# A change to a kernel

A Trainium2 kernel in raw Bass. Each change is traced through the code before it is run; then its result is given, and at the end why.

## The inputs

The reference program's inputs, by name, type and shape:

~~~text
L0_attn_x: float32 [4, 1024, 128]
L0_attn_w_q: float32 [128, 1024]
L0_attn_w_k: float32 [128, 1024]
L0_attn_w_v: float32 [128, 1024]
L0_attn_w_proj: float32 [1024, 128]
L0_attn_b_proj: float32 [128]
L0_attn_ln_gamma: float32 [128]
L0_attn_ln_beta: float32 [128]
L0_ffn_gate_w: float32 [32, 128]
L0_ffn_gate_bias: float32 [32]
L0_ffn_w_gate: float32 [32, 64, 128]
L0_ffn_w_up: float32 [32, 64, 128]
L0_ffn_w_down: float32 [32, 128, 64]
L0_ffn_sh_gate: float32 [128, 128]
L0_ffn_sh_up: float32 [128, 128]
L0_ffn_sh_down: float32 [128, 128]
L1_attn_W_qkv: float32 [128, 384]
L1_attn_b_qkv: float32 [384]
L1_attn_W_out: float32 [128, 128]
L1_attn_b_out: float32 [128]
L1_ffn_Wg: float32 [128, 8]
L1_ffn_bg: float32 [8]
L1_ffn_W1: float32 [8, 128, 512]
L1_ffn_b1: float32 [8, 512]
L1_ffn_W2: float32 [8, 512, 128]
L1_ffn_b2: float32 [8, 128]
L1_ffn_gamma: float32 [128]
L1_ffn_beta: float32 [128]
L2_attn_A_real: float32 [128]
L2_attn_A_imag: float32 [128]
L2_attn_B_real: float32 [128]
L2_attn_B_imag: float32 [128]
L2_attn_C_real: float32 [128]
L2_attn_C_imag: float32 [128]
L2_attn_D: float32 [128]
L2_ffn_w_router: float32 [128, 8]
L2_ffn_b_router: float32 [8]
L2_ffn_w1: float32 [8, 128, 512]
L2_ffn_b1: float32 [8, 512]
L2_ffn_w2: float32 [8, 512, 128]
L2_ffn_b2: float32 [8, 128]
L3_attn_Wq: float32 [128, 256]
L3_attn_bq: float32 [256]
L3_attn_Wk: float32 [128, 256]
L3_attn_bk: float32 [256]
L3_attn_Wv: float32 [128, 256]
L3_attn_bv: float32 [256]
L3_attn_Wg: float32 [128, 256]
L3_attn_bg: float32 [256]
L3_attn_Wo: float32 [256, 128]
L3_attn_bo: float32 [128]
L3_ffn_index_b: int32 [256]
L3_ffn_index_t: int32 [256]
L3_ffn_sw1: float32 [64, 128]
L3_ffn_sb1: float32 [64]
L3_ffn_sw2: float32 [64, 128]
L3_ffn_sb2: float32 [64]
L3_ffn_sw3: float32 [128, 64]
L3_ffn_sb3: float32 [128]
L3_ffn_s_ln_g: float32 [64]
L3_ffn_s_ln_b: float32 [64]
L3_ffn_sg_w: float32 [1, 128]
L3_ffn_sg_b: float32 [1]
L3_ffn_eg_w: float32 [8, 128]
L3_ffn_eg_b: float32 [8]
L3_ffn_exp_bias: float32 [8]
L3_ffn_ew1: float32 [8, 64, 128]
L3_ffn_eb1: float32 [8, 64]
L3_ffn_ew2: float32 [8, 64, 128]
L3_ffn_eb2: float32 [8, 64]
L3_ffn_ew3: float32 [8, 128, 64]
L3_ffn_eb3: float32 [8, 128]
L3_ffn_sel_ln_g: float32 [64]
L3_ffn_sel_ln_b: float32 [64]
~~~

## The kernel

This version passes the check below. Parts that the changes do not touch are left out, as marked.

~~~python
import concourse.bass as bass
from concourse import mybir
from contextlib import ExitStack
F32 = mybir.dt.float32
F16 = mybir.dt.float16
BF16 = mybir.dt.bfloat16
I32 = mybir.dt.int32
U32 = mybir.dt.uint32
ALU = mybir.AluOpType
ACT = mybir.ActivationFunctionType
AX = mybir.AxisListType
P = 128
D = 128
BATCH, SEQ = 4, 1024
TOK = BATCH * SEQ
NT = TOK // P
CH = 512
NCH = TOK // CH
TPC = CH // P
DMA = 16
# ... lines 21 to 30 left out
    def sb(self, name, shape, dt=F32):
        return self.stack.enter_context(self.nc.sbuf_tensor(f"{self.name}_{name}", shape, dt))
    def ps(self, name, shape, dt=F32):
        return self.stack.enter_context(self.nc.psum_tensor(f"{self.name}_{name}", shape, dt))
    def sem(self, name):
        self.sems.append(self.nc.alloc_semaphore(f"{self.name}_{name}"))
        return self.sems[-1]
# ... lines 38 to 41 left out
        self.eng, self.sem, self.n = eng, sem, 0
# ... lines 43 to 50 left out
def make_identity(nc, ident):
    with Stage(nc, "ident") as st:
        cleared, made = st.sem("cleared"), st.sem("made")
# ... lines 54 to 61 left out
def layernorm_stage(nc, ident, x_d, x, xn, xnT):
    NG = 4
    GT = NT // NG
    with Stage(nc, "norm0") as st:
# ... lines 66 to 68 left out
        loaded = [st.sem(f"loaded{g}") for g in range(NG)]
# ... lines 70 to 77 left out
        def _(dve):
            link = Chain(dve, dve_step)
            for g in range(NG):
                c = slice(g * GT, (g + 1) * GT)
                dve.wait_ge(loaded[g], DMA)
                tiles = range(g * GT, (g + 1) * GT)
# ... lines 84 to 116 left out
def wide_attention_stage(nc, ident, xnT, w_q, w_k, w_v, o_d, scale_d, w_d):
# ... lines 118 to 122 left out
    KT = SEQ // P
    QT = qchunk // P
    UPC = QT * heads
    NC = SEQ // qchunk
    U = UPC * NC
    NI = BATCH * groups
    NPROB = 4
# ... lines 130 to 134 left out
    PARTS = ((0, 0), (0, 1), (1, 0))
# ... lines 136 to 139 left out
    with Stage(nc, "attn0") as st:
# ... lines 141 to 146 left out
        prob = st.sb("prob", [P, NPROB, SEQ])
        p_hi, p_lo = (st.sb(n, [P, 2, heads, KT, qchunk], F16) for n in ("p_hi", "p_lo"))
        nmax, sums = st.sb("nmax", [P, 2, U]), st.sb("sums", [P, 2, U])
# ... lines 150 to 155 left out
        score = st.ps("score", [P, 2, SEQ])
        turn = [st.ps(f"turn{n}", [P, KH, P]) for n in range(2)]
        acc = st.ps("acc", [P, CH])
# ... lines 159 to 179 left out
        def _(sp):
            def load_in(i, slot, split_w):
                b, g = i // groups % BATCH, i % groups
                for part in range(2):
                    sp.dma_start(xb[part][:, slot, :], x_all[part][:, bass.ds(b * SEQ, SEQ)]).then_inc(in_loaded[slot], DMA)
                    sp.dma_start(w[part][:, slot, :, :], split_w[part][:, :, bass.ds(g * P, P)]).then_inc(in_loaded[slot], DMA)
            def stack_k(i, slot):
                sp.wait_ge(lo_ready, 4 * i + 2)
                for h in range(heads):
                    for dst, src in zip(k, (hi, lo)):
                        for r in range(2):
                            sp.dma_start(dst[r * HD:(r + 1) * HD, slot, h, :], src[h * HD:(h + 1) * HD, 1, :]).then_inc(stacked[slot], DMA)
            def stack_q(i, slot):
                sp.wait_ge(lo_ready, 4 * i + 4)
                for h in range(heads):
                    for r, src in enumerate((hi, lo)):
                        sp.dma_start(q[r * HD:(r + 1) * HD, slot, h, :], src[h * HD:(h + 1) * HD, 0, :]).then_inc(stacked[slot], DMA)
            def store(i, c):
                s = c % 2
                sp.wait_ge(normed, NC * i + c + 1)
                b, g = i // groups, i % groups
                sp.dma_start(o_d[bass.ds(g, 1), :, bass.ds(b * SEQ + c * qchunk, qchunk)].rearrange("a r t -> (a r) t"), out[:, s, :]
                             ).then_inc(out_stored[s], DMA)
# ... lines 203 to 211 left out
            def body(i, slot, first, final):
# ... lines 213 to 215 left out
                if not final:
                    sp.wait_ge(made, 6 * (i + 1))
                    load_in(i + 2, slot, w_d)
                    if not first:
                        sp.wait_ge(scored, U * i)
# ... lines 221 to 226 left out
            for which, src in enumerate((w_q, w_k, w_v)):
                sp.dma_start(w_in[:, which, :], src).then_inc(w_loaded, DMA)
# ... lines 229 to 231 left out
            for part in range(2):
                sp.dma_start(w_d[part], w_all[part]).then_inc(w_stored, DMA)
# ... lines 234 to 243 left out
            for s in range(2):
                sp.wait_ge(out_stored[s], DMA * NC * NI // 2)
            sp.wait_ge(in_loaded[0], DMA * INS * (NI // 2 + 1))
        @block.tensor
        def _(pe):
            def scores(i, slot, u, first):
                if u == 0:
                    pe.wait_ge(stacked[slot], (i // 2 + 1) * STACKS * DMA)
                if not (first and u < 2):
                    pe.wait_ge(exped, U * i + u - 1)
                c, r = divmod(u, UPC)
                t, h = divmod(r, heads)
                qt = c * QT + t
                for half in range(SEQ // CH):
                    for n in range(NK):
                        last = nc.tensor.matmul(score[:, u % 2, half * CH:(half + 1) * CH],
                                                q[:, slot, h, qt * P:(qt + 1) * P],
                                                k[n][:, slot, h, half * CH:(half + 1) * CH], start=(n == 0), stop=(n == NK - 1))
                last.then_inc(scored, 1)
            def turn_unit(n, u, any_before):
                pe.wait_ge(exped, n + 1)
# ... lines 265 to 287 left out
            def weigh(g, slot, c, tiles, any_before):
                if tiles[0] == 0:
                    pe.wait_ge(split_lo, 2 * UPC * (g + 1))
                    if any_before:
                        pe.wait_ge(normed, g)
                for t in tiles:
                    for n, (vs, ps) in enumerate(((v_hi, p_hi), (v_hi, p_lo), (v_lo, p_hi))):
                        for h in range(heads):
                            last = nc.tensor.matmul(acc[h * HD:(h + 1) * HD, :], vs[:, slot, t, h * HD:(h + 1) * HD],
                                                    ps[:, c % 2, h, t, :], start=(t == 0 and n == 0), stop=(t == KT - 1 and n == 2))
                if tiles[-1] == KT - 1:
                    last.then_inc(weighed, 1)
# ... lines 300 to 345 left out
        def _(act):
            def split(g, c, n, u, any_used):
                t, h = divmod(u % UPC, heads)
                for half in range(2):
                    act.wait_ge(turned, 2 * n + half + 1)
                    if any_used and half == 0:
                        act.wait_ge(weighed, g - 1)
                    nc.scalar.activation(p_hi[:, c % 2, h, half * KH:(half + 1) * KH, t * P:(t + 1) * P], turn[half][:], ACT.Copy,
                                         scale=PROB_SCALE).then_inc(split_hi, 1)
            def body(i, slot, first, final):
                for u in range(U):
                    act.wait_ge(maxed, U * i + u + 1)
                    if not (first and u < NPROB):
                        act.wait_ge(turned, 2 * (U * i + u - NPROB + 1))
                    nc.scalar.activation(prob[:, u % NPROB, :], score[:, u % 2, :], ACT.Exp,
                                         bias=nmax[:, slot, u:u + 1], accum_out=sums[:, slot, u:u + 1]).then_inc(exped, 1)
# ... lines 362 to 366 left out
            def take(i, slot, what, half, any_before):
                n = list(PIECES.values()).index((what, half))
                act.wait_ge(made, 6 * i + n + 1)
                if what == "v":
                    if any_before and half == 0:
                        act.wait_ge(weighed, NC * (i - 1))
# ... lines 373 to 379 left out
            for n, (src, parts, scale) in enumerate(inputs()):
                if n == 1:
                    act.wait_ge(w_loaded, 3 * DMA)
                nc.scalar.activation(parts[0], src, ACT.Copy, scale=scale).then_inc(all_hi, 1)
# ... lines 384 to 388 left out
        def _(dve):
# ... lines 390 to 396 left out
            def maximum(i, slot, u):
                dve.wait_ge(scored, U * i + u + 1)
                nc.vector.tensor_reduce(nmax[:, slot, u:u + 1], score[:, u % 2, :], AX.X, ALU.max, negate=True).then_inc(maxed, 1)
            def invert(g, slot, c):
                dve.wait_ge(exped, UPC * (g + 1))
# ... lines 402 to 407 left out
            def normalise(i, c, any_before):
                g, s = NC * i + c, c % 2
                nth = NC // 2 * i + c // 2
                dve.wait_ge(weighed, g + 1)
# ... lines 412 to 416 left out
            def take_low(i, slot, what, half):
                n = list(PIECES.values()).index((what, half))
                if what == "v":
                    own = (slice(None), slot, slice(half * TPC, (half + 1) * TPC), slice(None))
                    dve.wait_ge(v_hi_ready, 2 * i + half + 1)
                    nc.vector.scalar_tensor_tensor(out=v_lo[own], in0=small[:].rearrange("p (t e) -> p t e", t=TPC), scalar=SCALE[what],
# ... lines 423 to 427 left out
                own = (slice(None), WHICH[what], slice(half * CH, (half + 1) * CH))
                nc.vector.scalar_tensor_tensor(out=lo[own], in0=small[:], scalar=SCALE[what], in1=hi[own],
                                               op0=ALU.mult, op1=ALU.subtract).then_inc(lo_ready, 1)
            def body(i, slot, first, final):
                if first:
                    maximum(i, slot, 0)
                for u in range(U):
                    if u + 1 < U:
                        maximum(i, slot, u + 1)
                    elif not final:
                        maximum(i + 1, 1 - slot, 0)
                    c, r = divmod(u, UPC)
# ... lines 440 to 443 left out
                    if not (first and u == 0):
                        last_c = (u - 1) // UPC
                        split(NC * i + last_c, last_c % NC, U * i + u - 1, (u - 1) % U, not (first and last_c < 2))
# ... lines 447 to 450 left out
            for n, (src, parts, scale) in enumerate(inputs()):
                dve.wait_ge(all_hi, n + 1)
                nc.vector.scalar_tensor_tensor(out=parts[1], in0=src, scalar=scale, in1=parts[0], op0=ALU.mult, op1=ALU.subtract
                                               ).then_inc(all_lo, 1)
            for what, half in PIECES.values():
                take_low(0, 0, what, half)
            iterations(dve, body)
            invert(G - 1, 1, NC - 1)
            normalise(NI - 1, NC - 2, True)
            split(G - 1, NC - 1, U * NI - 1, U - 1, True)
            inv_copy(G - 1, NC - 1)
            normalise(NI - 1, NC - 1, True)
# ... lines 463 to 509 stand in the diff
                body(2 * j + 1, 1, False, False)
                body(2 * j + 2, 0, False, False)
# ... lines 512 to 540 stand in the diff
                for n, dst in enumerate((o_d, l_d)):
                    for h in range(HG):
                        sp.dma_start(dst.rearrange("(g h r) t -> h g r t", h=HG, r=R)[
                                         h, bass.ds(g, 1), :, bass.ds(b * SEQ + half * CH, CH)].rearrange("a r t -> (a r) t"),
                                     out[h * COL + n * R:h * COL + (n + 1) * R, half, :]).then_inc(stored, DMA)
# ... lines 546 to 700 stand in the diff
def output_projection(nc, name, o_d, sums_d, scale, w, bias, residual, s, beside=None):
    KH = o_d.shape[0] // P
    with Stage(nc, name) as st:
        o = st.sb("o", [P, 2, KH, CH])
        wt = st.sb("wt", [P, KH, D])
        bias_b = st.sb("bias_b", [P, D])
        sums = st.sb("sums", [P, 2, KH, CH]) if sums_d is not None else None
        y = st.sb("y", [P, 2, TPC, D]) if residual else None
        acc = st.ps("acc", [P, 2, TPC, D])
# ... lines 710 to 725 left out
        def _(sp):
            if job:
                job.load(sp)
            sp.dma_start(wt[:], w.rearrange("(k p) d -> p k d", p=P)).then_inc(consts, DMA)
            sp.dma_start(bias_b[:], broadcast_rows(bias)).then_inc(consts, DMA)
            def load(i, slot, first):
                if not first:
                    sp.wait_ge(projected, i - 1)
                sp.dma_start(o[:, slot, :, :], o_d.rearrange("(k p) t -> p k t", p=P)[:, :, bass.ds(i * CH, CH)]
                             ).then_inc(o_loaded[slot], DMA)
                if sums_d is not None:
                    sp.dma_start(sums[:, slot, :, :], sums_d.rearrange("(k p) t -> p k t", p=P)[:, :, bass.ds(i * CH, CH)]
                                 ).then_inc(o_loaded[slot], DMA)
            iterations(sp, load)
# ... lines 740 to 780 left out
def combine_stage(nc, name, ident, x, s, s_norm, f_d, f_turned, f_norm, x_out, xn_d, xnT, weight_d=None, place_d=None):
    NG = 4
    GT = NT // NG
    wide = [P, GT, D]
    with Stage(nc, name) as st:
# ... lines 786 to 790 left out
        if picks:
# ... lines 792 to 794 left out
            gathered = [st.sem(f"gathered{g}") for g in range(NG)]
# ... lines 796 to 802 left out
        loaded = [st.sem(f"loaded{g}") for g in range(NG)]
        var_ready, std_ready, f_ready, gated, xn_ready, x_ready = (
            st.sem(n) for n in ("var_ready", "std_ready", "f_ready", "gated", "xn_ready", "x_ready"))
        turned, evacuated, stored = (st.sem(n) for n in ("turned", "evacuated", "stored"))
# ... lines 807 to 820 left out
        def _(sp):
# ... lines 822 to 829 left out
            for g in range(NG):
                if not picks and not f_turned:
                    sp.dma_start(f[:, grp(g), :], rows(f_d)[:, grp(g), :]).then_inc(loaded[g], DMA)
            for g in range(NG):
                if last_stage:
                    sp.wait_ge(x_ready, g + 1)
                    sp.dma_start(rows(x_out)[:, grp(g), :], x[:, grp(g), :]).then_inc(stored, DMA)
                elif xn_d is not None:
                    sp.wait_ge(xn_ready, g + 1)
                    sp.dma_start(rows(xn_d)[:, grp(g), :], s[:, grp(g), :]).then_inc(stored, DMA)
            if last_stage or xn_d is not None:
                sp.wait_ge(stored, DMA * NG)
        @block.vector
        def _(dve):
            link = Chain(dve, dve_step)
            roots = [0]
            def normalise(out, src, norm, eps):
# ... lines 847 to 852 left out
                nc.vector.tensor_scalar(var[:].unsqueeze(2), moments[:, :, 1:2], eps, None, ALU.add).then_inc(var_ready, 1)
# ... lines 854 to 866 left out
            def ahead(g):
                if not picks and not f_turned:
                    dve.wait_ge(loaded[g], DMA)
                if s_norm:
                    link(normalise(s[:, grp(g), :], s[:, grp(g), :], s_norm, s_norm[2]))
                if f_turned:
                    dve.wait_ge(f_tp, g + 1)
                    src = ftp[:]
                else:
                    src = f[:, grp(g), :]
# ... lines 877 to 887 left out
                if f_norm:
                    normalise(f[:, grp(g), :], src, f_norm, f_norm[2]).then_inc(f_ready, 1)
                elif f_turned:
                    nc.vector.tensor_copy(f[:, grp(g), :], src).then_inc(f_ready, 1)
# ... lines 892 to 926 left out
        def _(act):
# ... lines 928 to 932 left out
            def ahead(g):
# ... lines 934 to 938 left out
                else:
                    act.wait_ge(loaded[g], DMA)
# ... lines 941 to 952 left out
def grouped_routing_stage(nc, ident, xnT, w, bias, cT_d):
    E = 32
    PARTS = 3
    with Stage(nc, "route0") as st:
        wr, wT = st.sb("wr", [E, D]), st.sb("wT", [P, E])
        bias_b = st.sb("bias_b", [P, E])
        score, pick, tmp = (st.sb(n, [P, NT, E]) for n in ("score", "pick", "tmp"))
        comb = st.sb("comb", [P, NT, E])
        rest = st.sb("rest", [P, NT, E])
        parts = st.sb("parts", [P, NT, PARTS, E], BF16)
# ... lines 963 to 965 left out
        pair, pair2 = st.sb("pair", [P, NT, 8, 8]), st.sb("pair2", [P, NT, 8, 8])
        before = st.sb("before", [P, 8, 8])
# ... lines 968 to 973 left out
        consts, made, stored = (st.sem(n) for n in ("consts", "made", "stored"))
# ... lines 975 to 1071 left out
def gated_experts_stage(nc, ident, xnT, cT_d, weights, fT):
# ... lines 1073 to 1077 left out
    PARTS = ((0, 0), (0, 1), (1, 0))
    NX = 4
    with Stage(nc, "experts0") as st:
# ... lines 1081 to 1092 left out
        acc = st.ps("acc", [P, CH])
# ... lines 1094 to 1256 left out
class ExpertWeights:
    LOADS = 3
# ... lines 1259 to 1261 left out
        sb = lambda n, width: ctx.enter_context(nc.sbuf_tensor(f"{name}_{n}", [P, width], F32))
        self.w1, self.b1, self.w2 = (sb(n, E * F) for n in ("w1", "b1", "w2"))
    def load(self, sp, loaded):
        w1_d, b1_d, w2_d, _ = self.weights_d
        sp.dma_start(self.w1[:].rearrange("d (e f) -> d e f", e=w1_d.shape[0]), w1_d.rearrange("e d f -> d e f")).then_inc(loaded, DMA)
        sp.dma_start(self.b1[:], broadcast_rows(b1_d.rearrange("e f -> (e f)"))).then_inc(loaded, DMA)
        sp.dma_start(self.w2[:].rearrange("p (k d) -> p k d", d=D), w2_d.rearrange("e (k p) d -> p (e k) d", p=P)).then_inc(loaded, DMA)
class RowScatter:
# ... lines 1270 to 1273 left out
        self.loaded, self.sent, self.weights_in = st.sem("send_loaded"), st.sem("sent"), st.sem("weights_in")
    def load(self, sp):
        sp.dma_start(self.send[:], self.send_d[:]).then_inc(self.loaded, DMA)
        if self.held is None:
            sp.dma_start(self.rows[:], rows(self.xn_d)).then_inc(self.loaded, DMA)
        self.weights.load(sp, self.weights_in)
# ... lines 1280 to 1288 left out
class RowGather:
# ... lines 1290 to 1292 left out
        self.loaded, self.got = st.sem("place_loaded"), st.sem("got")
    def load(self, sp):
        sp.dma_start(self.place[:], self.place_d[:]).then_inc(self.loaded, DMA)
# ... lines 1296 to 1303 left out
def dispatch_stage(nc, name, kind, xnT, w, bias, blocks, xs_d, send_d, place_d, weight_d, expert_d):
# ... lines 1305 to 1310 left out
    with Stage(nc, name) as st:
# ... lines 1312 to 1314 left out
        score, shifted, mask, hot, weight, keep, rank, place, place2 = (
            st.sb(n, full) for n in ("score", "shifted", "mask", "hot", "weight", "keep", "rank", "place", "place2"))
        pair, pair2 = st.sb("pair", [P, NT, E, E]), st.sb("pair2", [P, NT, E, E])
        before = st.sb("before", [P, E, E])
# ... lines 1319 to 1323 left out
        slot, kept, send = (st.sb(n, [P, 2, NT]) for n in ("slot", "kept", "send"))
        wsel = st.sb("wsel", [P, 2, NT])
        send_i, slot_i = st.sb("send_i", [P, 2, NT], I32), st.sb("slot_i", [P, 2, NT], I32)
        first_i, first = st.sb("first_i", [P, blocks], I32), st.sb("first", [P, blocks])
# ... lines 1328 to 1333 left out
        (consts, made, zero_made, zeroed, logits, shifted_ready, exped, dve_step, mask_ready, counted, maps_ready, stored) = (st.sem(n) for n in names)
# ... lines 1335 to 1359 left out
        def _(pe):
            mm = nc.tensor.matmul
# ... lines 1362 to 1461 left out
def sorted_experts_stage(nc, name, ident, blocks, xs_d, expert_d, weights, y_d):
# ... lines 1463 to 1465 left out
    UNROLL = 4
    NL = blocks // UNROLL
    assert blocks % UNROLL == 0 and NL >= 3
    with Stage(nc, name) as st:
# ... lines 1470 to 1482 left out
        stored, loaded = st.sem("stored"), [st.sem(f"loaded{u}") for u in range(UNROLL)]
# ... lines 1484 to 1512 left out
        def _(pe):
            mm = nc.tensor.matmul
# ... lines 1515 to 1603 left out
def project_l1(nc, xnT, w_qkv, b_qkv, q_d, k_d, v_d):
    HEADS, HD, GROUP = 16, 8, 4
    with Stage(nc, "proj1") as st:
        w, b_col, bv_b = st.sb("w", [P, 3 * D]), st.sb("b_col", [P, 2]), st.sb("bv_b", [P, D])
        full, rest = st.sb("full", [P, 2, CH]), st.sb("rest", [P, 2, CH])
        part = [st.sb(f"part{n}", [P, 2, TOK], BF16) for n in range(3)]
        v = st.sb("v", [P, NT, D])
        ps = st.ps("ps", [P, 4, CH])
        consts, made, full_ready, step, parts_ready, v_ready, stored = (
# ... lines 1613 to 1794 left out
def linear_attention_stage(nc, ident, xnT, Wq, bq, Wk, bk, Wv, bv, Wg, bg, Wo, bo, s):
# ... lines 1796 to 1800 left out
    with Stage(nc, "linattn") as st:
# ... lines 1802 to 1810 left out
        sc, prob, probT = (st.sb(n, [P, BATCH, P]) for n in ("sc", "prob", "probT"))
        nmax, total = st.sb("nmax", [P, BATCH]), st.sb("total", [P, BATCH])
# ... lines 1813 to 1836 left out
        def _(sp):
            def load(n, slot):
                sp.dma_start(xc[:, slot, :, :], xnT.rearrange("d (b t) -> d b t", b=BATCH)[:, :, bass.ds(n % NCHUNK * P, P)]
                             ).then_inc(x_loaded[slot], DMA)
# ... lines 1841 to 1862 left out
        def _(pe):
            mm = nc.tensor.matmul
# ... lines 1865 to 1964 left out
        def _(dve):
# ... lines 1966 to 1976 left out
            def body(n, slot, first, final):
                link = Chain(dve, step)
                STEPS = 4
# ... lines 1980 to 2018 left out
def shared_ffn_stage(nc, ident, xnT, sw1, sb1, sw2, sb2, sw3, sb3, ln_g, ln_b, f_d):
    H = 64
    wide = [P, TPC, H]
    with Stage(nc, "shared") as st:
# ... lines 2023 to 2040 left out
        x_loaded, stored = [st.sem(f"x_loaded{s}") for s in range(2)], st.sem("stored")
# ... lines 2042 to 2073 left out
        def _(pe):
            mm = nc.tensor.matmul
# ... lines 2076 to 2103 left out
        def _(act):
# ... lines 2105 to 2110 left out
            def copy_out(i, slot):
                act.wait_ge(out_ready, i + 1)
                nc.scalar.activation(y[:, bass.ds(i * TPC, TPC), :], out[:, slot, :, :], ACT.Copy).then_inc(out_copied, 1)
# ... lines 2114 to 2126 left out
        def _(dve):
            V = nc.vector
            dve.wait_ge(consts, NCONST * DMA)
            def body(i, slot, first, final):
                STEPS = 9
# ... lines 2132 to 2148 left out
                V.tensor_tensor(zs, zs, beta[:].unsqueeze(1).to_broadcast(wide), ALU.add).then_inc(z_ready, 1)
            iterations(dve, body)
def routed_ffn_stage(nc, ident, xn_d, f_d, index_b, index_t, sg_w, sg_b, eg_w, eg_b, exp_bias, ew1, eb1, ew2, eb2, ew3, eb3,
                     ln_g, ln_b):
    M = index_b.shape[0] // P
# ... lines 2154 to 2156 left out
    with Stage(nc, "routed") as st:
        ib, it = st.sb("ib", [P, M], I32), st.sb("it", [P, M], I32)
        fb, ft, neg = (st.sb(n, [P, M]) for n in ("fb", "ft", "neg"))
        row = st.sb("row", [P, M], I32)
# ... lines 2161 to 2168 left out
        before = st.sb("before", [P, E, E])
# ... lines 2170 to 2172 left out
        pair, pair2 = st.sb("pair", [P, M, E, E]), st.sb("pair2", [P, M, E, E])
# ... lines 2174 to 2179 left out
        score = st.ps("score", [P, M, E + 1])
# ... lines 2181 to 2184 left out
        (consts, made, idx_loaded, row_ready, gathered, turned, copied, scored, sig_done, step, two_ready, two_done, projected,
         silu_done, var_ready, std_ready, z_ready, out_ready, old_loaded, new_ready, stored) = (st.sem(n) for n in names)
# ... lines 2187 to 2191 left out
        def _(sp):
            for m in range(M):
                for dst, src in ((ib, index_b), (it, index_t)):
                    sp.dma_start(dst[:, m:m + 1], column(src[m * P:(m + 1) * P])).then_inc(idx_loaded, DMA)
            for dst, src in ((raw[:, 0, :, :], ew1.rearrange("(k e) h d -> (e h) k d", e=2)),
# ... lines 2197 to 2202 left out
                sp.dma_start(dst, src).then_inc(consts, DMA)
        @block.gpsimd
        def _(pool):
# ... lines 2206 to 2216 left out
            for m in range(M):
                pool.indirect_dma_start(out=f_d[:, :], out_offset=at(m), in_=new[:, m, :], in_offset=None).then_inc(stored, DMA)
            pool.wait_ge(stored, DMA * M)
        @block.tensor
        def _(pe):
            mm = nc.tensor.matmul
# ... lines 2223 to 2242 left out
            last.then_inc(scored, 1)
# ... lines 2244 to 2264 left out
        def _(act):
# ... lines 2266 to 2271 left out
            act.wait_ge(scored, 1)
            nc.scalar.activation(sc[:], score[:], ACT.Sigmoid).then_inc(sig_done, 1)
# ... lines 2274 to 2276 left out
            nc.scalar.activation(two[:], two[:], ACT.Exp).then_inc(two_done, 1)
# ... lines 2278 to 2284 left out
        def _(dve):
# ... lines 2286 to 2294 left out
            V.tensor_copy(row[:], fb[:]).then_inc(row_ready, 1)
# ... lines 2296 to 2314 left out
            V.tensor_tensor(two[:], two[:], over(red[:].unsqueeze(2), [P, M, 2]), ALU.subtract).then_inc(two_ready, 1)
# ... lines 2316 to 2341 left out
def recurrent_block_kernel(nc, a, out):
    def scratch(name, shape, dt=F32):
        return nc.dram_tensor(name, shape, dt).ap()
    def inputs(prefix, names):
        return [a[prefix + n] for n in names.split()]
    xn = scratch("xn", [TOK, D])
    f = scratch("f", [TOK, D])
    cT = scratch("cT", [96, TOK], BF16)
    BLOCKS = 2 * TOK // P + 8
    sorted_x, sorted_y = scratch("sorted_x", [BLOCKS * P, D]), scratch("sorted_y", [BLOCKS * P, D])
    send, place = scratch("send", [P, 2, NT], I32), scratch("place", [P, 2, NT], I32)
    pick_weight, owner = scratch("pick_weight", [P, 2, NT]), scratch("owner", [1, BLOCKS], I32)
    with ExitStack() as ctx:
        ident = ctx.enter_context(nc.sbuf_tensor("identity", [P, P], F32))
# ... lines 2356 to 2365 left out
        o0 = scratch("o0", [8, P, TOK])
        wide_attention_stage(nc, ident, xnT, *inputs("L0_attn_", "w_q w_k w_v"), o0, scratch("inv0", [2, 8, P]),
                             scratch("w0", [2, P, 3, SEQ], F16))
        output_projection(nc, "out0", o0.rearrange("g r t -> (g r) t"), None, None, a["L0_attn_w_proj"], a["L0_attn_b_proj"], True, s)
        grouped_routing_stage(nc, ident, xnT, a["L0_ffn_gate_w"], a["L0_ffn_gate_bias"], cT)
        with ExitStack() as held:
            fT = held.enter_context(nc.sbuf_tensor("fT", [P, TOK], F32))
            gated_experts_stage(nc, ident, xnT, cT, inputs("L0_ffn_", "w_gate w_up w_down sh_gate sh_up sh_down"), fT)
            combine_stage(nc, "mix0", ident, x, s, (a["L0_attn_ln_gamma"], a["L0_attn_ln_beta"], 1e-6), fT, True, None, None, None, xnT)
        q1, k1 = scratch("q1", [3, P, TOK], BF16), scratch("k1", [3, P, TOK], BF16)
        v1, o1, sums1 = scratch("v1", [4, TOK, 32]), scratch("o1", [P, TOK]), scratch("sums1", [P, TOK])
        dispatch(1, "top2", BLOCKS, "Wg bg")
# ... lines 2378 to 2384 stand in the diff
            picked = [held.enter_context(nc.sbuf_tensor(f"picked{j}", [P, NT, D], F32)) for j in range(2)]
            output_projection(nc, "out1", o1, sums1, D ** -0.5, a["L1_attn_W_out"], a["L1_attn_b_out"], False, s,
                              lambda st: RowGather(st, sorted_y, place, picked))
            combine_stage(nc, "mix1", ident, x, s, None, picked, False, (a["L1_ffn_gamma"], a["L1_ffn_beta"], 1e-5), None, xn, xnT,
                          pick_weight)
        ROOM = 5 * TOK // 4 // P
        dispatch(2, "capacity", ROOM, "w_router b_router")
        with ExitStack() as held:
            weights = ExpertWeights(held, nc, "experts2", inputs("L2_ffn_", "w1 b1 w2 b2"))
            ssm_stage(nc, ident, xnT, *inputs("L2_attn_", "A_real A_imag B_real B_imag C_real C_imag D"), s,
# ... lines 2395 to 2402 left out
def kernel(**inputs):
# ... lines 2404 to 2409 left out
    for name, value in inputs.items():
# ... lines 2411 to 2413 left out
    out = nc.dram_tensor("out", (BATCH, SEQ, D), F32, kind="ExternalOutput").ap()
    recurrent_block_kernel(nc, args, out)
    return _run(nc, [arrays], core_ids=[0]).results[0]["out"]
~~~

## The check

Each version is built for the chip and then run in the instruction-level simulator with its race detector on. The run must end, and the outputs must be finite and agree with the reference within bounds. A version can fail by a data race, a semaphore race, a deadlock, NaN or inf, wrong values, a read of memory that it has not written, or a refusal by the build. The simulator fills memory that was never written with NaN and refuses most reads of bytes that still belong to an earlier tile. The race detector takes semaphore waits and drains, with what follows from them, as order. Queue order serves between TensorE's matmuls and transposes, except in the row-tile case below; on another engine it does not order a compute instruction's write after an earlier compute instruction's read, whatever the distance. It also counts as data races, when nothing orders them, two engines on one PSUM bank and 32-partition quadrant, reads included; two matmuls from different row tiles of one tiling mode into one bank and quadrant; and two Pool instructions in which different Q7 cores both read or both write the same 16 partitions, the cores being counted from each operand's start partition. A wait on an engine's compute instruction covers its earlier compute instructions. Most reads of SBUF or PSUM bytes last written under another tensor's name are refused, padding included.

## Change 1, to the kernel above

~~~diff
--- before.py
+++ after.py
@@ -463,47 +463,48 @@
 def narrow_attention_stage(nc, ident, q_d, k_d, v_d, o_d, l_d, max_d, beside):
     HEADS, R = 16, 8
     HG = 4
+    PAIR = 2
+    NP = HG // PAIR
     COL = P // HG
     NG = HEADS // HG
     Q_PARTS, K_PARTS = (0, 0, 1, 1, 0, 2), (0, 1, 0, 1, 2, 0)
     STACK = len(Q_PARTS) * R
-    SHIFT = 64
+    ROWS = P // PAIR
     NI = BATCH * NG
-    QT, KT = SEQ // P, SEQ // P
+    KT = SEQ // P
     NQ = SEQ // CH
-    PAIRS = NQ * KT
-    U = 2 * PAIRS
-    ITEMS = HG * QT * 2
-    NPROB = 8
-    NPEEK = 3
-    AHEAD = 6
-    PER_PAIR = ITEMS // PAIRS
-    assert U % NPROB == 0 and NI % 2 == 0
+    STEPS = NQ * KT
+    U = STEPS * NP
+    TILES = U * PAIR
+    NPROB = 4 * HG
+    RING = 3
+    NPEEK = 2
+    LEAD = 10
+    HALF_ITEMS = U // NQ
+    BLK = 32
+    assert NI % 2 == 0 and NP == 2 and NQ == 2 and TILES % NPROB == 0 and HG * TPC <= BLK
     with Stage(nc, "attn1") as st:
-        qm, km = st.sb("qm", [P, 2, HG, SEQ], BF16), st.sb("km", [P, 2, HG, SEQ], BF16)
-        qe, ke = st.sb("qe", [P, 2, HG, SEQ], BF16), st.sb("ke", [P, 2, HG, SEQ], BF16)
+        qe, ke = st.sb("qe", [P, 2, NP, SEQ], BF16), st.sb("ke", [P, 2, NP, SEQ], BF16)
         v = st.sb("v", [P, 2, KT, HG, COL])
-        prob = st.sb("prob", [P, NPROB, 2, CH])
-        half_max = st.sb("half_max", [P, ITEMS // 2, 2])
-        nmax = st.sb("nmax", [P, ITEMS // 2])
-        nmaxT = st.sb("nmaxT", [ITEMS // 2, P], BF16)
+        prob = st.sb("prob", [P, NPROB, CH])
+        half_max = st.sb("half_max", [P, 2, HG, KT])
+        nmax, nmaxT = st.sb("nmax", [P, NQ, BLK], BF16), st.sb("nmaxT", [P, NQ, BLK], BF16)
         out = st.sb("out", [P, NQ, CH])
         job = beside(st)
-        peek = st.ps("peek", [P, NPEEK, CH])
-        score = st.ps("score", [P, 2, 2, CH])
+        peek = st.ps("peek", [P, NPEEK, PAIR, CH])
+        score = st.ps("score", [P, RING, CH])
         acc = st.ps("acc", [P, CH])
-        loaded_m, loaded_e, shift_in = ([st.sem(f"{n}{s}") for s in range(2)] for n in ("loaded_m", "loaded_e", "shift_in"))
-        shift_out, stored = st.sem("shift_out"), st.sem("stored")
-        first_zeroed, ke_zeroed, row_set = (st.sem(n) for n in ("first_zeroed", "ke_zeroed", "row_set"))
-        zeroed, peeked, maxed, merged, scored, exped, weighed, read_out, max_ready = (
-            st.sem(n) for n in ("zeroed", "peeked", "maxed", "merged", "scored", "exped", "weighed", "read_out", "max_ready"))
+        loaded, v_loaded, shift_in = ([st.sem(f"{n}{s}") for s in range(2)] for n in ("loaded", "v_loaded", "shift_in"))
+        shift_out, stored, cleared = st.sem("shift_out"), st.sem("stored"), st.sem("cleared")
+        peeked, maxed, merged, max_ready, scored, exped, weighed, read_out = (
+            st.sem(n) for n in ("peeked", "maxed", "merged", "max_ready", "scored", "exped", "weighed", "read_out"))
         block = st.block()
-        LOADS_M, LOADS_E = 2 * len(Q_PARTS), 2 * len(Q_PARTS) + HG
+        LOADS = 2 * len(Q_PARTS) * PAIR
+        SHIFTS = PAIR
         STORES = 2 * HG
-        MSTEPS = ITEMS + 1
-        def peek_items(i, u):
-            first = (u + AHEAD) % U // 2 * PER_PAIR
-            return i + (1 if u < U - AHEAD else 2), range(first, first + 1) if u % 2 == 0 else range(first + 1, first + PER_PAIR)
+        BLOCKS = P // BLK
+        def item_beside(i, slot, k):
+            return (i + 1, 1 - slot, k - LEAD) if k >= LEAD else (i, slot, k - LEAD + U)
         def iterations(eng, body):
             body(0, 0, True, False)
             with eng.Fori(0, (NI - 2) // 2) as j:
@@ -512,29 +513,29 @@
             body(NI - 1, 1, False, True)
         @block.sync
         def _(sp):
-            def load_stack(dst, src, order, i, slot, sem):
-                b, g = i // NG % BATCH, i % NG
-                for blk, part in enumerate(order):
-                    sp.dma_start(dst[blk * R:(blk + 1) * R, slot, :, :],
-                                 src[part][bass.ds(g * HG * R, HG * R), bass.ds(b * SEQ, SEQ)].rearrange("(h r) t -> r h t", r=R)
-                                 ).then_inc(sem, DMA)
-            def load_m(i, slot):
-                load_stack(qm, q_d, Q_PARTS, i, slot, loaded_m[slot])
-                load_stack(km, k_d, K_PARTS, i, slot, loaded_m[slot])
-            def load_e(i, slot):
+            def load(i, slot):
                 b, g = i // NG, i % NG
-                load_stack(qe, q_d, Q_PARTS, i, slot, loaded_e[slot])
-                load_stack(ke, k_d, K_PARTS, i, slot, loaded_e[slot])
+                for dst, src, order in ((qe, q_d, Q_PARTS), (ke, k_d, K_PARTS)):
+                    for blk, part in enumerate(order):
+                        parts = src[part][bass.ds(g * HG * R, HG * R), bass.ds(b * SEQ, SEQ)].rearrange("(m n r) t -> n r m t", n=PAIR, r=R)
+                        for n in range(PAIR):
+                            sp.dma_start(dst[n * ROWS + blk * R:n * ROWS + (blk + 1) * R, slot, :, :], parts[n]).then_inc(loaded[slot], DMA)
+            def load_v(i, slot):
+                b, g = i // NG, i % NG
                 for h in range(HG):
                     sp.dma_start(v[:, slot, :, h, 0:R],
                                  v_d[bass.ds(g, 1), bass.ds(b * SEQ, SEQ), h * R:(h + 1) * R].rearrange("a (t p) e -> p (a t) e", p=P)
-                                 ).then_inc(loaded_e[slot], DMA)
-            def shift(i, slot):
-                sp.wait_ge(max_ready, i + 1)
-                sp.dma_start(max_d[slot], nmaxT[:]).then_inc(shift_out, DMA)
-                sp.wait_ge(shift_out, DMA * (i + 1))
-                sp.dma_start(qe[SHIFT:SHIFT + 1, slot, :, :],
-                             max_d[slot].rearrange("(a h t) p -> a h (t p)", a=1, h=HG)).then_inc(shift_in[slot], DMA)
+                                 ).then_inc(v_loaded[slot], DMA)
+            def shift(i, slot, c):
+                sp.wait_ge(max_ready, NQ * i + c + 1)
+                for j in range(BLOCKS):
+                    sp.dma_start(max_d[slot, c].rearrange("a (j q) -> a j q", j=BLOCKS)[:, j, :],
+                                 nmaxT[j * BLK:j * BLK + HG * TPC, c, :]).then_inc(shift_out, DMA)
+                sp.wait_ge(shift_out, DMA * BLOCKS * (NQ * i + c + 1))
+                for n in range(PAIR):
+                    row = n * ROWS + STACK
+                    sp.dma_start(qe[row:row + 1, slot, :, c * CH:(c + 1) * CH],
+                                 max_d[slot, c].rearrange("(a m n t) q -> n a m (t q)", a=1, m=NP, n=PAIR)[n]).then_inc(shift_in[slot], DMA)
             def store(i, half):
                 b, g = i // NG, i % NG
                 sp.wait_ge(read_out, NQ * i + half + 1)
@@ -546,155 +547,139 @@
             def body(i, slot, first, final):
                 if not final:
                     if not first:
-                        sp.wait_ge(weighed, PAIRS * i)
-                    load_e(i + 1, 1 - slot)
-                    sp.wait_ge(peeked, MSTEPS * (i + 1))
-                    load_m(i + 2, slot)
+                        sp.wait_ge(scored, U * i)
+                    load(i + 1, 1 - slot)
+                    if not first:
+                        sp.wait_ge(weighed, STEPS * i)
+                    load_v(i + 1, 1 - slot)
                 if not first:
                     store(i - 1, 1)
+                shift(i, slot, 1)
                 store(i, 0)
                 if not final:
-                    shift(i + 1, 1 - slot)
-            sp.wait_ge(first_zeroed, 2)
-            load_m(0, 0)
-            sp.wait_ge(zeroed, 4)
-            sp.wait_ge(ke_zeroed, 1)
-            load_e(0, 0)
-            load_m(1, 1)
+                    shift(i + 1, 1 - slot, 0)
+            sp.wait_ge(cleared, 5)
+            load(0, 0)
+            load_v(0, 0)
             job.load(sp)
-            shift(0, 0)
+            shift(0, 0, 0)
             iterations(sp, body)
             store(NI - 1, 1)
             sp.wait_ge(stored, DMA * STORES * NQ * NI)
-            sp.wait_ge(loaded_m[0], DMA * LOADS_M * (NI // 2 + 1))
         @block.gpsimd
         def _(pool):
-            nc.gpsimd.memset(qe[:], 0.0).then_inc(zeroed, 1)
-            nc.gpsimd.memset(ke[:], 0.0).then_inc(ke_zeroed, 1)
-            nc.gpsimd.memset(v[:], 1.0).then_inc(zeroed, 1)
-            for t in (qm, km):
-                nc.gpsimd.memset(t[:, 1, :, :], 0.0).then_inc(zeroed, 1)
+            for n in range(PAIR):
+                row = n * ROWS + ROWS // 2
+                nc.gpsimd.memset(ke[row:row + ROWS // 2, :, :, :], 1.0).then_inc(cleared, 1)
+            pool.wait_ge(cleared, PAIR)
+            nc.gpsimd.memset(v[:], 1.0).then_inc(cleared, 1)
+            for c in range(NQ):
+                nc.gpsimd.memset(nmax[:, c, :], 0.0).then_inc(cleared, 1)
             job.run(pool)
         @block.tensor
         def _(pe):
             mm = nc.tensor.matmul
-            def peek_step(i, slot, k, first):
-                if k == 0:
-                    pe.wait_ge(loaded_m[slot], DMA * LOADS_M * (i // 2 + 1))
-                    if not first:
-                        pe.wait_ge(max_ready, i)
-                elif k == ITEMS:
-                    pe.wait_ge(merged, i + 1)
-                    nc.tensor.transpose(peek[0:ITEMS // 2, 0, 0:P], nmax[:], ident[:]).then_inc(peeked, 1)
-                    return
-                elif k >= NPEEK:
-                    pe.wait_ge(maxed, ITEMS * i + k - NPEEK + 1)
-                h, t, half = k // (2 * QT), k // 2 % QT, k % 2
-                mm(peek[:, k % NPEEK, :], qm[:, slot, h, t * P:(t + 1) * P], km[:, slot, h, half * CH:(half + 1) * CH],
-                   start=True, stop=True).then_inc(peeked, 1)
-            def score_unit(i, slot, u, first):
-                pair, hp = u // 2, u % 2
-                half, t = pair // KT, pair % KT
-                if u == 0:
-                    pe.wait_ge(loaded_e[slot], DMA * LOADS_E * (i // 2 + 1))
-                    pe.wait_ge(shift_in[slot], DMA * (i // 2 + 1))
-                if not (first and u < 2):
-                    pe.wait_ge(exped, U * i + u - 1)
-                for n in range(2):
-                    h = 2 * hp + n
-                    last = mm(score[:, u % 2, n, :], ke[:, slot, h, t * P:(t + 1) * P], qe[:, slot, h, half * CH:(half + 1) * CH],
+            def look(i, slot, m, first):
+                c, pair, t, half = m // HALF_ITEMS, m // KT % NP, m // HALF_ITEMS * TPC + m % KT // 2, m % 2
+                if m == 0:
+                    pe.wait_ge(loaded[slot], DMA * LOADS * (i // 2 + 1))
+                if not (first and m < NPEEK):
+                    pe.wait_ge(maxed, U * i + m - NPEEK + 1)
+                for n in range(PAIR):
+                    r = slice(n * ROWS, n * ROWS + STACK)
+                    last = mm(peek[:, m % NPEEK, n, :], qe[r, slot, pair, t * P:(t + 1) * P], ke[r, slot, pair, half * CH:(half + 1) * CH],
+                              start=True, stop=True)
+                last.then_inc(peeked, 1)
+            def scores(i, slot, k, first):
+                s, pair = divmod(k, NP)
+                c, t = divmod(s, KT)
+                if s % KT == 0 and pair == 0:
+                    pe.wait_ge(shift_in[slot], DMA * SHIFTS * (NQ * (i // 2) + c + 1))
+                if not (first and k < 1):
+                    pe.wait_ge(exped, TILES * i + max(PAIR * k - RING + 2, 0))
+                for n in range(PAIR):
+                    r = slice(n * ROWS, n * ROWS + STACK + 1)
+                    last = mm(score[:, (PAIR * k + n) % RING, :], ke[r, slot, pair, t * P:(t + 1) * P], qe[r, slot, pair, c * CH:(c + 1) * CH],
                               start=True, stop=True)
                 last.then_inc(scored, 1)
-            def weigh(i, slot, pair, first):
-                half, t = pair // KT, pair % KT
-                pe.wait_ge(exped, U * i + 2 * pair + 2)
-                if t == 0 and not (first and half == 0):
-                    pe.wait_ge(read_out, NQ * i + half)
+            def weigh(i, slot, s, first):
+                c, t = divmod(s, KT)
+                pe.wait_ge(exped, TILES * i + HG * (s + 1))
+                if s == 0:
+                    pe.wait_ge(v_loaded[slot], DMA * HG * (i // 2 + 1))
+                if t == 0 and not (first and c == 0):
+                    pe.wait_ge(read_out, NQ * i + c)
                 for h in range(HG):
-                    last = mm(acc[h * COL:(h + 1) * COL, :], v[:, slot, t, h, :],
-                              prob[:, (2 * pair + h // 2) % NPROB, h % 2, :], start=(t == 0), stop=(t == KT - 1))
+                    last = mm(acc[h * COL:(h + 1) * COL, :], v[:, slot, t, h, :], prob[:, (HG * s + h) % NPROB, :],
+                              start=(t == 0), stop=(t == KT - 1))
                 last.then_inc(weighed, 1)
             def body(i, slot, first, final):
-                for u in range(U):
-                    n, items = peek_items(i, u)
-                    items = [] if final else items
-                    peek_slot = 1 - slot if u < U - AHEAD else slot
-                    if u == U - AHEAD and not final:
-                        peek_step(i + 1, 1 - slot, ITEMS, False)
-                    elif not final:
-                        peek_step(n, peek_slot, items[0], False)
-                    if u + 1 < U:
-                        score_unit(i, slot, u + 1, first)
-                    elif not final:
-                        score_unit(i + 1, 1 - slot, 0, False)
-                    if u == U - AHEAD and not final:
-                        peek_step(n, peek_slot, items[0], False)
-                    for k in items[1:]:
-                        peek_step(n, peek_slot, k, False)
-                    if u % 2 and u >= 3:
-                        weigh(i, slot, (u - 3) // 2, first)
-                    elif u % 2 and not first:
-                        weigh(i - 1, 1 - slot, PAIRS - 1, False)
-            pe.wait_ge(first_zeroed, 2)
-            for k in range(ITEMS + 1):
-                peek_step(0, 0, k, True)
-            pe.wait_ge(row_set, 1)
-            for k in range(AHEAD // 2 * PER_PAIR):
-                peek_step(1, 1, k, False)
-            score_unit(0, 0, 0, True)
+                for s in range(STEPS):
+                    for p in range(NP):
+                        n, n_slot, m = item_beside(i, slot, NP * s + p)
+                        if not (final and n_slot != slot):
+                            look(n, n_slot, m, False)
+                        if s + 1 < STEPS:
+                            scores(i, slot, NP * (s + 1) + p, first)
+                        elif not final:
+                            scores(i + 1, 1 - slot, p, False)
+                    weigh(i, slot, s, first)
+            for m in range(U - LEAD):
+                look(0, 0, m, True)
+            for p in range(NP):
+                scores(0, 0, p, True)
             iterations(pe, body)
-            weigh(NI - 1, 1, PAIRS - 1, False)
         @block.scalar
         def _(act):
             def read(i, half, any_before):
-                act.wait_ge(weighed, PAIRS * i + (half + 1) * KT)
+                act.wait_ge(weighed, STEPS * i + (half + 1) * KT)
                 if any_before:
-                    act.wait_ge(stored, DMA * STORES * (NQ * i + half))
+                    act.wait_ge(stored, DMA * STORES * (NQ * i + half - 1))
                 nc.scalar.activation(out[:, half, :], acc[:], ACT.Copy).then_inc(read_out, 1)
             def body(i, slot, first, final):
-                for u in range(U):
-                    act.wait_ge(scored, U * i + u + 1)
-                    if not (first and u < NPROB):
-                        act.wait_ge(weighed, PAIRS * i + (u - NPROB) // 2 + 1)
-                    nc.scalar.activation(prob[:, u % NPROB, :, :], score[:, u % 2, :, :], ACT.Exp).then_inc(exped, 1)
-                    if u == 2 and not first:
+                for n in range(TILES):
+                    act.wait_ge(scored, U * i + n // PAIR + 1)
+                    if not (first and n < NPROB):
+                        act.wait_ge(weighed, STEPS * i + (n - NPROB) // HG + 1)
+                    nc.scalar.activation(prob[:, n % NPROB, :], score[:, n % RING, :], ACT.Exp).then_inc(exped, 1)
+                    if n == PAIR - 1 and not first:
                         read(i - 1, 1, True)
-                    if u == 2 * KT + 2:
+                    if n == TILES // 2 + PAIR - 1:
                         read(i, 0, not first)
             iterations(act, body)
             read(NI - 1, 1, True)
         @block.vector
         def _(dve):
             V = nc.vector
-            def peek_step(i, k):
-                dve.wait_ge(peeked, MSTEPS * i + k + 1)
-                V.tensor_reduce(half_max[:, k // 2, k % 2:k % 2 + 1], peek[:, k % NPEEK, :], AX.X, ALU.max, negate=True
+            def maximum(i, m):
+                c, pair, t, half = m // HALF_ITEMS, m // KT % NP, m // HALF_ITEMS * TPC + m % KT // 2, m % 2
+                dve.wait_ge(peeked, U * i + m + 1)
+                V.tensor_reduce(half_max[:, half, PAIR * pair:PAIR * (pair + 1), t], peek[:, m % NPEEK, :, :], AX.X, ALU.max, negate=True
                                 ).then_inc(maxed, 1)
-            def merge(i, any_before):
-                dve.wait_ge(maxed, ITEMS * (i + 1))
-                V.tensor_tensor(nmax[:].unsqueeze(2), half_max[:, :, 0:1], half_max[:, :, 1:2], ALU.min).then_inc(merged, 1)
-                dve.wait_ge(peeked, MSTEPS * (i + 1))
+            def merge(i, c, any_before):
+                tiles = slice(c * TPC, (c + 1) * TPC)
+                dve.wait_ge(maxed, U * i + (c + 1) * HALF_ITEMS)
+                V.tensor_tensor(nmax[:, c, 0:HG * TPC].rearrange("p (h t) -> p h t", h=HG), half_max[:, 0, :, tiles], half_max[:, 1, :, tiles],
+                                ALU.min).then_inc(merged, 1)
+                dve.wait_ge(merged, NQ * i + c + 1)
                 if any_before:
-                    dve.wait_ge(shift_out, DMA * i)
-                V.tensor_copy(nmaxT[:], peek[0:ITEMS // 2, 0, 0:P]).then_inc(max_ready, 1)
+                    dve.wait_ge(shift_out, DMA * BLOCKS * (NQ * (i - 1) + c + 1))
+                V.transpose(nmaxT[:, c, :], nmax[:, c, :]).then_inc(max_ready, 1)
             def body(i, slot, first, final):
-                if final:
-                    return
-                for u in range(U):
-                    if u == U - AHEAD:
-                        merge(i + 1, True)
-                    n, items = peek_items(i, u)
-                    for k in items:
-                        peek_step(n, k)
-            for t in (qm, km):
-                V.memset(t[:, 0, :, :], 0.0).then_inc(first_zeroed, 1)
-            for k in range(ITEMS):
-                peek_step(0, k)
-            dve.wait_ge(ke_zeroed, 1)
-            V.memset(ke[SHIFT:SHIFT + 1, :, :, :], 1.0).then_inc(row_set, 1)
-            merge(0, False)
-            for k in range(AHEAD // 2 * PER_PAIR):
-                peek_step(1, k)
+                for k in range(U):
+                    n, n_slot, m = item_beside(i, slot, k)
+                    if final and n_slot != slot:
+                        return
+                    maximum(n, m)
+                    if m == U - 1:
+                        merge(n, 1, not first)
+                    elif m == HALF_ITEMS - 1:
+                        merge(n, 0, True)
+            dve.wait_ge(cleared, 5)
+            for m in range(U - LEAD):
+                maximum(0, m)
+                if m == HALF_ITEMS - 1:
+                    merge(0, 0, False)
             iterations(dve, body)
 def broadcast_rows(vec, n=P):
     return vec.partition_broadcast(n)
@@ -2378,7 +2363,7 @@
         project_l1(nc, xnT, a["L1_attn_W_qkv"], a["L1_attn_b_qkv"], q1, k1, v1)
         with ExitStack() as held:
             weights = ExpertWeights(held, nc, "experts1", inputs("L1_ffn_", "W1 b1 W2 b2"))
-            narrow_attention_stage(nc, ident, q1, k1, v1, o1, sums1, scratch("max1", [2, 32, P], BF16),
+            narrow_attention_stage(nc, ident, q1, k1, v1, o1, sums1, scratch("max1", [2, 2, 16, P], BF16),
                                    lambda st: RowScatter(st, s, None, send, sorted_x, weights))
             sorted_experts(1, BLOCKS, weights)
         with ExitStack() as held:
~~~

### Trace

1. Hunks in order.
   - Constants: PAIR=2, NP=2, ROWS=64, STACK=48, KT=8, STEPS=16, U=32, TILES=64, NPROB=16, RING=3, NPEEK=2, LEAD=10, HALF_ITEMS=16, STORES=8.
   - Tensors: `qm`/`km` go, `nmax` and `nmaxT` become bf16 [P,2,32], `peek` [P,2,2,512], `score` [P,3,512].
   - Semaphores: `loaded`, `v_loaded`, `shift_in` per slot; `shift_out`, `stored`, `cleared` single.
   - SP: loads split by n, shift per half c, new body order.
   - Pool: five memsets.
   - PE: `look`, `scores`, `weigh` reordered.
   - ACT: one exp per tile, and the `stored` wait in `read` loses one.
   - DVE: `maximum`, `merge`, and `V.transpose` in place of the PE transpose.
   - Call site: `max1` becomes [2,2,16,P].

2. Space. PSUM: peek 4 banks, score 3, acc 1, 8 in all, which fits. SBUF: `prob` stays at 32 KiB per partition and the two other stacks shrink, so no growth matters.

3. Is everything written before it is read? Loads fill `qe` and `ke` rows n*64..n*64+47. `ke[row:row + ROWS // 2...]` writes 1.0 to partitions 32-63 and 96-127, so rows 48 and 112 are ones. `qe` row 48/112 comes from the shift DMA. `look` reads 48 rows and `scores` reads 49. `nmax` columns 16-31 come from Pool, and DVE waits `cleared` 5 before transposing. SP's wait on 5 precedes the loads that PE waits for. Nothing unwritten is read.

4. Does the shift row carry the right maxima? For m=13: c=0, pair=1, t=2, half=1, and the result goes to `half_max[:,1,2:4,2]`. Items 0-15 cover t 0-3 for both pairs, which is what merge c=0 reads. The Trainium skill's Vector page says DVE transposes independent 32×32 blocks, so `nmaxT[32j+a, c, q]` is nmax of partition 32j+q, item a. The four DMAs reassemble [16,128] in (h t) order, and "(a m n t) q" agrees with h=2m+n. The values are right.

5. Score ring at an iteration boundary, since 64%3=1. Tiles 61, 62, 63 use banks 1, 2, 0; the next iteration's tiles 0, 1 use 0, 1. `max(PAIR * k - RING + 2, 0)` at k=0 gives 64i, so all older exps are done. At k=1 it gives 64i+1, which frees bank 0 for tile 3. At k=31 it gives 61, covering tiles 59 and 60, the old users of banks 2 and 0. The two row tiles of one call use different banks, and a bank moving from row tile 0 to row tile 1 has an exp between. The ring holds.

6. Peek: `look` m waits 32i+m-1, so the reduce of m-2 has finished; at m=0 this is 32i-1, item 30, same slot. n=0 and n=1 write separate banks. Clean.

7. DVE hazards without queue order. Next-iteration writes to `half_max` come after `dve.wait_ge(merged, NQ * i + c + 1)`. The rewrite of `nmax[:,c]` follows a wait on later `maxed` counts, which cover the earlier transpose. `nmaxT` is held by `shift_out` at 64*(2(i-1)+c+1). SP waits for each shift's full count before its next shift, so no later shift can fill that count. Closed.

8. `shift_in[slot]`: could shift (i,1) fill the wait for (i,0)? For i=0, shift (0,1) needs max_ready 2, hence look m=31, which PE issues after its c=0 wait in the prologue. For i≥1, SP first passes `store(i - 1, 1)`, needing the read after exp tile 1 of i, which follows that wait. The counts are exact. `loaded[slot]` and `v_loaded[slot]` have one load group outstanding per slot.

9. Deadlock? Prologue: look 0-21, merge (0,0) at m=15, shift, scores 0-1. Body i: load(i+1) needs scored 32i, and look(i+1,0) comes at k=10. Shift (i,1) needs look m=31 at k=9, and scores want it at s=7. Exp 33, then `read(i,0)`, needs weighed 16i+8; PE issues weigh 7 after scores k=17, which needs only exped 64i+33. Boundary: scores(i+1,k=1) needs exp 0 of i+1, whose prob slot needs weighed 16(i+1)-3. `read(i,1)` waits for weigh 15, which PE reaches next. The last body returns at k=10 in DVE and skips the same looks in PE. No cycle appears.

10. `prob`: exp n waits for the weigh of n-16, and 64%16=0, so the ring is continuous. `acc` reuse waits `read_out`; its four heads start groups in separate quadrants. `load_v` waits weighed 16i.

11. `out` and `stored`. Number a read or store N=2i+half. `read` now waits `DMA * STORES * (NQ * i + half - 1)`, that is 128*(N-1). It overwrites `out[:, half]`, last read by store N-2. What can supply 128*(N-1)? Store N-1 is issued once `read_out` reaches N, before read N. So up to 128*N increments on the one `stored` semaphore may be outstanding or landed.

12. By hand with N=2, `read(1,0)`: the wait is 128. Store 0 (from `out[:,0]`) was issued in SP body 0. Store 1 waits read_out 2, set by `read(0,1)` after tile 1 of body 1, whose own `stored` wait is 0. SP then issues store 1's eight DMAs. ACT reaches `read(1,0)` after tile 33, with both stores issued and neither one's count waited for.

13. Does anything between wait for store 0's increments? SP between the stores waits on `max_ready`, `shift_out`, `scored`, `weighed` and `read_out`, none incremented by a store. The only other `stored` waits are later reads and the final total. The Trainium skill's DMA page says completion is not FIFO per issuing engine, and warns that two DMAs in flight on one semaphore let a later one fill an earlier one's count. To the race detector, increments of store 1 can therefore meet 128 as well as those of store 0. The removed form waited for 128*N, everything issued by then, so it had no such ambiguity. The middle trip N=16 waits 1920 with 2048 possible; the last, N=31, waits 3840 with 3968 possible.

14. Remaining places. `max_d[slot,c]` is rewritten two iterations on, after PE consumed the earlier shift_in. The final `stored` wait is the full total. `job.load` uses its own semaphores.

15. Weighing: layout, banks, rings and liveness close. The one fault is the shared `stored` count, relaxed by one store. It is a wait that increments of two different stores can meet. It is first met at `read(1,0)`. The forecast is a semaphore race, with a data race on `out` as the less likely label.

Verdict before the run: it fails with a semaphore race (chance of passing: 14 in 100).

### Result

The version failed with a semaphore race.

~~~text
SemaphoreRace: Activation (I-10767) waits for semaphore $110 attn1_stored >= 128, which can be met by SP (I-8270) (incremented it to 16), SP (I-8271) (incremented it to 32), SP (I-8272) (incremented it to 48), SP (I-8273) (incremented it to 64), SP (I-8274) (incremented it to 80), SP (I-8275) (incremented it to 96), SP (I-8276) (incremented it to 112), SP (I-8277) (incremented it to 128) and also by SP (I-8410) (incremented it to 144), SP (I-8415) (incremented it to 160), SP (I-8420) (incremented it to 176), SP (I-8425) (incremented it to 192), SP (I-8426) (incremented it to 208), SP (I-8427) (incremented it to 224), SP (I-8428) (incremented it to 240), SP (I-8429) (incremented it to 256): on hardware the wait may pass after either.
~~~

## Why change 1 failed

Another version passed the same check. Against the failing version:

~~~diff
--- before.py
+++ after.py
@@ -536,8 +536,10 @@
                     row = n * ROWS + STACK
                     sp.dma_start(qe[row:row + 1, slot, :, c * CH:(c + 1) * CH],
                                  max_d[slot, c].rearrange("(a m n t) q -> n a m (t q)", a=1, m=NP, n=PAIR)[n]).then_inc(shift_in[slot], DMA)
-            def store(i, half):
+            def store(i, half, any_before):
                 b, g = i // NG, i % NG
+                if any_before:
+                    sp.wait_ge(stored, DMA * STORES * (NQ * i + half))
                 sp.wait_ge(read_out, NQ * i + half + 1)
                 for n, dst in enumerate((o_d, l_d)):
                     for h in range(HG):
@@ -553,9 +555,9 @@
                         sp.wait_ge(weighed, STEPS * i)
                     load_v(i + 1, 1 - slot)
                 if not first:
-                    store(i - 1, 1)
+                    store(i - 1, 1, True)
                 shift(i, slot, 1)
-                store(i, 0)
+                store(i, 0, not first)
                 if not final:
                     shift(i + 1, 1 - slot, 0)
             sp.wait_ge(cleared, 5)
@@ -564,7 +566,7 @@
             job.load(sp)
             shift(0, 0, 0)
             iterations(sp, body)
-            store(NI - 1, 1)
+            store(NI - 1, 1, True)
             sp.wait_ge(stored, DMA * STORES * NQ * NI)
         @block.gpsimd
         def _(pool):
~~~

The removed line in `read` waited for `DMA * STORES * (NQ * i + half)`, which is every store issued by then. The change subtracts one, but all stores still share the one semaphore `stored`.

With `STORES` = 8, each store adds 8 × 16 = 128. `read(1, 0)` waits for 128 and means `store(0, 0)`, the last reader of `out[:, 0, :]`. By then `store(0, 1)` has been issued as well, because SP issues it once `read_out` reaches 2. The message shows this: I-8270 to I-8277 count to 128, I-8410 to I-8429 (eight ids) from 144 to 256. Activation I-10767 could pass on either set.

In the repair, `store` first waits for `DMA * STORES * (NQ * i + half)` when `any_before` holds. The calls pass `not first` for `store(i, 0)` and True otherwise, so only the very first store skips the wait. No store is issued until all earlier ones have landed, so a later one cannot fill the count. This cures the fault.

The deciding rule comes from the message and the Trainium skill's DMA page, which says DMA completion is not FIFO per issuing engine and that two DMAs in flight on one semaphore can fill each other's count. It was not run on a chip.

The trace in hindsight. Steps 11 to 13 decided it: the wait `128*(N-1)`, the two stores whose increments can meet it, and the missing order between them. The named wait is the one in the message, 128 at `read(1,0)`. Recounted: N=16 gives 1920 against 2048, N=31 gives 3840 against 3968, the boundary tiles 61, 62 and 63 fall in banks 1, 2 and 0, and the PSUM total is 8 banks. The result settles step 15's doubt between a semaphore race and a data race on `out` for what is reported first. The passing version has the same layout, rings and boundaries. No step rested on left-out lines.

To carry over. When a wait on a semaphore shared by several DMAs is loosened to allow one more in flight, check whether the later DMA's increments can reach the awaited count before the earlier DMA has finished.
